# Table-weight gated MLP, attention heads, column-gated projection and ternary-weight MLP

A Trainium2 kernel in raw Bass, and a series of changes to it. Each change is traced through the code, then its result is given.

The kernel runs three blocks over 2,048 rows of 256 columns kept in `acc`: a front MLP whose weights are picked from a 16-entry table by four index bits, a block over 16 attention heads, and a back block with a gated projection and a squared-ReLU MLP on ternary weights. Most float32 operands are split into a float32r upper part and a remainder, so that TensorE sums several partial products in PSUM. ScalarE makes the upper parts, and the vector engine or GpSimd subtracts to get the remainders. Each engine runs its own instruction list, and counted semaphores such as `kv_done`, `ql_done` and `y_done` order every hand-over. Small rotating buffers (`cand`, `yt`, `h32`, the PSUM banks) are reused after waits that cover their last reader.

## The inputs

The reference program's inputs, by name, type and shape:

~~~text
L0_attn_resid_pre: float32 [2, 1024, 256]
L0_attn_W_Q: float32 [16, 256, 128]
L0_attn_W_K: float32 [16, 256, 128]
L0_attn_W_V: float32 [16, 256, 128]
L0_attn_W_O: float32 [16, 128, 256]
L0_attn_b_Q: float32 [16, 128]
L0_attn_b_K: float32 [16, 128]
L0_attn_b_V: float32 [16, 128]
L0_attn_b_O: float32 [256]
L0_ffn_lut: float32 [16]
L0_ffn_gate_idx: int32 [688, 256]
L0_ffn_up_idx: int32 [688, 256]
L0_ffn_down_idx: int32 [256, 688]
L1_attn_W_in: float32 [256, 768]
L1_attn_b_in: float32 [768]
L1_attn_W_out: float32 [256, 256]
L1_attn_b_out: float32 [256]
L1_attn_gamma: float32 [256]
L1_attn_beta: float32 [256]
L1_ffn_w_fc: float32 [640, 256]
L1_ffn_w_proj: float32 [256, 640]
~~~

## The kernel

This version passes the check below. Parts that the changes do not touch are left out, as marked.

~~~python
from contextlib import ExitStack
import concourse.bass as bass
from concourse import mybir
F32 = mybir.dt.float32
F32R = mybir.dt.float32r
I32 = mybir.dt.int32
ALU = mybir.AluOpType
ACT = mybir.ActivationFunctionType
AX = mybir.AxisListType
P = 128
B, S, D = 2, 1024, 256
T = B * S // P
KT = D // P
H, DH = 16, 128
CH = 512
EPS = 1e-5
SCALE = float(DH) ** -0.5
INTER = 688
IT = 6
ISIZE = [115] * 4 + [114] * 2
IOFF = [sum(ISIZE[:i]) for i in range(IT)]
LUT = 16
HID = 640
HT = HID // P
# ... lines 25 to 28 left out
    def __add__(self, d):
        return Unit(self.h, self.o + d)
    def exists(self):
        return not isinstance(self.h, int) or 0 <= 2 * self.h + self.o < 2 * H
    def count(self, n, k):
        return self.h * (2 * n) + (n * self.o + k)
# ... lines 35 to 38 left out
def wait(eng, sem, value):
    if not isinstance(value, int) or value > 0:
        eng.wait_ge(sem, value)
def split_products(pe, out, parts, **flags):
    n = len(parts)
    for i, (whi, wlo, xhi, xlo) in enumerate(parts):
        pe.matmul(out, whi, xhi, start=(i == 0), stop=False, **flags)
        pe.matmul(out, whi, xlo, start=False, stop=False, **flags)
        last = pe.matmul(out, wlo, xhi, start=False, stop=(i == n - 1), **flags)
    return last
def front_block(nc, x, idx, lut, b_o, ident_d, acc, xt_hi, xt_lo, ident):
    G = 4
    TG = T // G
    WG = KT * INTER
    WCOLS = 2 * WG + IT * D
    with ExitStack() as ctx:
        def sb(name, shape, dt=F32):
            return ctx.enter_context(nc.sbuf_tensor(name, shape, dt))
        def pb(name, shape):
            return ctx.enter_context(nc.psum_tensor(name, shape, F32))
        def sem(name):
            return ctx.enter_context(nc.semaphore(name))
# ... lines 61 to 93 left out
        xt_hi_done = sem("f_xt_hi_done")
        xt_lo_done = sem("f_xt_lo_done")
        bo_done = sem("f_bo_done")
        dlut_done = sem("f_dlut_done")
        bits_done = sem("f_bits_done")
        cand_done = sem("f_cand_done")
        sel_done = sem("f_sel_done")
        whi_done = sem("f_whi_done")
        wlo_done = sem("f_wlo_done")
        gate_done = sem("f_gate_done")
        up_done = sem("f_up_done")
        silu_done = sem("f_silu_done")
        h_done = sem("f_h_done")
        hhi_done = sem("f_hhi_done")
        hlo_done = sem("f_hlo_done")
        down_step = sem("f_down_step")
        acc_done = sem("f_acc_done")
        PIECES = [(o + i * n, n) for o, n in ((0, WG // 4), (WG, WG // 4), (2 * WG, IT * D // 4))
                  for i in range(4)]
        def candidate(m, j, cols):
            return cand[:, m % 2, j - 1, 0:cols] if j else chosen[:, m % 3, 0:cols]
        block = ctx.enter_context(nc.Block())
        @block.sync
        def _(sp):
            sp.dma_start(lut_sb[:, :], lut[0, :].partition_broadcast(P)).then_inc(lut_in, 16)
            x_v = x.rearrange("(g t p) d -> g p t d", p=P, t=TG)
            for g in range(G):
                sp.dma_start(acc[:, g * TG:(g + 1) * TG, :], x_v[g]).then_inc(x_in[g], 16)
            sp.dma_start(bo[:, :], b_o[0, :].partition_broadcast(P)).then_inc(bo_in, 16)
        @block.scalar
        def _(act):
            act.dma_start(ident[:, :], ident_d).then_inc(ident_in, 16)
            for i, (a, b) in enumerate(((0, WG), (WG, 2 * WG), (2 * WG, WCOLS))):
                act.dma_start(idx_sb[:, a:b], idx[:, a:b]).then_inc(idx_in[i], 16)
            for g in range(G):
                act.wait_ge(var_done, g + 1)
                act.activation(std[:, g * TG:(g + 1) * TG], veps[:, g * TG:(g + 1) * TG],
                               ACT.Sqrt).then_inc(std_done, 1)
            def xt_upper(n):
                g, kt = n // KT, n % KT
                act.wait_ge(xt_tr, n + 1)
                act.activation(xt_hi[:, kt, g * CH:(g + 1) * CH], gate[n % 2][:, :],
                               ACT.Copy).then_inc(xt_hi_done, 1)
            def candidates(m):
                cols = PIECES[m][1]
                act.wait_ge(bits_done, 4 * m + 1)
                if m >= 2:
                    act.wait_ge(sel_done, 7 * (m - 1))
                if m >= 3:
                    act.wait_ge(whi_done, m - 2)
                    act.wait_ge(wlo_done, m - 2)
                for j in range(LUT // 2):
                    act.activation(candidate(m, j, cols), bit[:, m % 2, 0, 0:cols], ACT.Identity,
                                   bias=lut_sb[:, 2 * j:2 * j + 1],
                                   scale=dlut[:, j:j + 1]).then_inc(cand_done, 1)
            act.wait_ge(dlut_done, 1)
            candidates(0)
            for m, (off, cols) in enumerate(PIECES):
                if m < G:
                    for kt in range(KT):
                        xt_upper(KT * m + kt)
                if m + 1 < len(PIECES):
                    candidates(m + 1)
                act.wait_ge(sel_done, 7 * (m + 1))
                act.activation(w_hi[:, off:off + cols], candidate(m, 0, cols),
                               ACT.Copy).then_inc(whi_done, 1)
            with act.Fori(0, G) as c:
                for i in range(IT):
                    m = ISIZE[i]
                    act.wait_ge(gate_done, c * IT + i + 1)
                    if i >= 2:
                        act.wait_ge(h_done, c * IT + i - 1)
                    act.activation(sg[0:m, i % 2, :], gate[i % 2][0:m, :],
                                   ACT.Silu).then_inc(silu_done, 1)
                    act.wait_ge(h_done, c * IT + i + 1)
                    act.activation(ht_hi[0:m, i, :], h32[0:m, i % 2, :],
                                   ACT.Copy).then_inc(hhi_done, 1)
        @block.gpsimd
        def _(pool):
            pool.wait_ge(bo_in, 16)
            for m, (off, cols) in enumerate(PIECES):
                if m < G:
                    pool.wait_ge(xn_done, m + 1)
                    t = acc[:, m * TG:(m + 1) * TG, :]
                    pool.tensor_tensor(t, t, bo[:, :].unsqueeze(1).to_broadcast([P, TG, D]),
                                       ALU.add).then_inc(bo_done, 1)
                pool.wait_ge(whi_done, m + 1)
                pool.tensor_tensor(w_lo[:, off:off + cols], candidate(m, 0, cols),
                                   w_hi[:, off:off + cols].bitcast(F32), ALU.subtract).then_inc(wlo_done, 1)
            with pool.Fori(0, G) as c:
                for i in range(IT):
                    m = ISIZE[i]
                    pool.wait_ge(hhi_done, c * IT + i + 1)
                    pool.tensor_tensor(ht_lo[0:m, i, :], h32[0:m, i % 2, :],
                                       ht_hi[0:m, i, :].bitcast(F32), ALU.subtract).then_inc(hlo_done, 1)
        @block.vector
        def _(dve):
            def bits(m):
                off, cols = PIECES[m]
                if m % 4 == 0:
                    dve.wait_ge(idx_in[m // 4], 16)
                if m >= 2:
                    dve.wait_ge(cand_done, 8 * (m - 1))
                    dve.wait_ge(sel_done, 7 * (m - 1))
                for b in range(4):
                    dve.tensor_scalar(bit[:, m % 2, b, 0:cols], idx_sb[:, off:off + cols], 1 << b, None,
                                       ALU.bitwise_and).then_inc(bits_done, 1)
            dve.wait_ge(lut_in, 16)
            dve.tensor_tensor(dlut[:, :], lut_sb[:, :].rearrange("p (j two) -> p j two", two=2)[:, :, 1],
                              lut_sb[:, :].rearrange("p (j two) -> p j two", two=2)[:, :, 0],
                              ALU.subtract).then_inc(dlut_done, 1)
            for g in range(G):
                ts = range(g * TG, (g + 1) * TG)
# ... lines 207 to 215 left out
                dve.tensor_scalar(veps[:, g * TG:(g + 1) * TG], mv[:, g * TG:(g + 1) * TG, 1], EPS, None,
                                  ALU.add).then_inc(var_done, 1)
            for g in range(G):
                dve.wait_ge(std_done, g + 1)
# ... lines 220 to 227 left out
            for m, (off, cols) in enumerate(PIECES):
                if m + 1 < len(PIECES):
                    bits(m + 1)
                for n in range(KT * m, KT * (m + 1) if m < G else 0):
                    g, kt = n // KT, n % KT
                    dve.wait_ge(xt_hi_done, n + 1)
                    dve.tensor_tensor(xt_lo[:, kt, g * CH:(g + 1) * CH], gate[n % 2][:, :],
                                      xt_hi[:, kt, g * CH:(g + 1) * CH].bitcast(F32),
                                      ALU.subtract).then_inc(xt_lo_done, 1)
                n = 7 * m
                for b, step in ((1, 1), (2, 2), (3, 4)):
                    for j in range(0, LUT // 2, 2 * step):
                        dve.wait_ge(bits_done, 4 * m + 4)
                        dve.wait_ge(cand_done, 8 * m + min(j + 2 * step, 8))
                        if b > 1:
                            dve.wait_ge(sel_done, 7 * m + (2, 4, 6)[n - 7 * m - 4])
                        dve.copy_predicated(candidate(m, j, cols), bit[:, m % 2, b, 0:cols],
                                            candidate(m, j + step, cols)).then_inc(sel_done, 1)
                        n += 1
            with dve.Fori(0, G) as c:
                for i in range(IT):
# ... lines 249 to 253 left out
                    dve.tensor_tensor(h32[0:m, i % 2, :], up[i % 2][0:m, :], sg[0:m, i % 2, :],
                                      ALU.mult).then_inc(h_done, 1)
                dve.wait_ge(hlo_done, c * IT + IT)
                dve.wait_ge(down_step, c * IT + IT)
                dve.wait_ge(bo_done, G)
                t = acc[:, bass.ds(c * TG, TG), :]
                dve.tensor_tensor(t, t, down[:, :, 0:D], ALU.add).then_inc(acc_done, 1)
        @block.tensor
        def _(pe):
            pe.wait_ge(ident_in, 16)
            for n in range(G * KT):
                g, kt = n // KT, n % KT
                pe.wait_ge(xn_done, g + 1)
                if n >= 2:
                    pe.wait_ge(xt_lo_done, n - 1)
                for t in range(TG):
                    last = pe.transpose(gate[n % 2][:, t * P:(t + 1) * P],
                                        xn[:, g * TG + t, kt * P:(kt + 1) * P], ident[:, :])
                last.then_inc(xt_tr, 1)
            pe.wait_ge(xt_lo_done, G * KT)
            wg_hi, wu_hi = (w_hi[:, o:o + WG].rearrange("p (k n) -> p k n", k=KT) for o in (0, WG))
            wg_lo, wu_lo = (w_lo[:, o:o + WG].rearrange("p (k n) -> p k n", k=KT) for o in (0, WG))
            wd_hi = w_hi[:, 2 * WG:WCOLS].rearrange("p (k n) -> p k n", k=IT)
            wd_lo = w_lo[:, 2 * WG:WCOLS].rearrange("p (k n) -> p k n", k=IT)
            pe.wait_ge(wlo_done, 8)
            def down_products(c, i):
                m = ISIZE[i]
                pe.wait_ge(hlo_done, c * IT + i + 1)
                for t in range(TG):
                    o = down[:, t, 0:D]
                    hi, lo = ht_hi[0:m, i, t * P:(t + 1) * P], ht_lo[0:m, i, t * P:(t + 1) * P]
                    pe.matmul(o, hi, wd_hi[0:m, i, :], start=(i == 0), stop=False)
                    pe.matmul(o, hi, wd_lo[0:m, i, :], start=False, stop=False)
                    last = pe.matmul(o, lo, wd_hi[0:m, i, :], start=False, stop=(i == IT - 1))
                last.then_inc(down_step, 1)
            with pe.Fori(0, G) as c:
                xs = [(xt_hi[:, kt, bass.ds(c * CH, CH)], xt_lo[:, kt, bass.ds(c * CH, CH)])
                      for kt in range(KT)]
                for i in range(IT):
                    cols = slice(IOFF[i], IOFF[i] + ISIZE[i])
                    if i >= 2:
                        pe.wait_ge(h_done, c * IT + i - 1)
                    split_products(pe, gate[i % 2][0:ISIZE[i], :],
                                   [(wg_hi[:, kt, cols], wg_lo[:, kt, cols], *xs[kt]) for kt in range(KT)]
                                   ).then_inc(gate_done, 1)
                    split_products(pe, up[i % 2][0:ISIZE[i], :],
                                   [(wu_hi[:, kt, cols], wu_lo[:, kt, cols], *xs[kt]) for kt in range(KT)]
                                   ).then_inc(up_done, 1)
                pe.wait_ge(wlo_done, len(PIECES))
                pe.wait_ge(acc_done, c)
                for i in range(IT):
                    down_products(c, i)
def heads_block(nc, w_qkv, w_o, tri_d, cos_d, sin_d, rec_rows, acc, xt_hi, xt_lo, ident):
    QT = S // P
    K0, Q0, K1, Q1, V0, V1 = range(6)
    KMAT, QMAT = 0, 1
    MQKV = KT * DH
    RAW = 3 * MQKV + 3
    LAG = 2
    TJ = [0, 1, 2, 3, 4, 6, 8, 10, 12]
    JOBS = [("proj", 1, K0), ("tr", -1, 8), ("tr", -1, 9),
# ... lines 315 to 321 left out
    with ExitStack() as ctx:
        def sb(name, shape, dt=F32):
            return ctx.enter_context(nc.sbuf_tensor(name, shape, dt))
        def sem(name):
            return ctx.enter_context(nc.semaphore(name))
# ... lines 327 to 354 left out
        scores = [ctx.enter_context(nc.psum_tensor(f"a_scores{i}", [P, S], F32)) for i in range(2)]
        banks = [ctx.enter_context(nc.psum_tensor(f"a_bank{i}", [P, CH], F32)) for i in range(4)]
# ... lines 357 to 424 left out
        def _(sp):
            def load_qkv(n):
                wait(sp, wlo_done, n * 2)
                sp.dma_start(raw[:, :], w_qkv[bass.ds(n, 1), :, :].rearrange("o p c -> p (o c)")
                             ).then_inc(raw_in, 16)
            def load_o(n):
                wait(sp, wolo_done, n)
                sp.dma_start(raw_o[:, :], w_o[bass.ds(n, 1), :, :].rearrange("o p c -> p (o c)")
                             ).then_inc(raw_o_in, 16)
            def spread(u, c):
                sp.wait_ge(rec_done, u.count(2, c + 1))
                sp.dma_start(rec_rows[c, :].rearrange("(t p) -> p t", p=P),
                             rec[:, c, :], allow_slow_non_contiguous=True).then_inc(rec_out, 16)
                sp.wait_ge(rec_out, u.count(32, 16 * c + 16))
                sp.dma_start(rec_bc[:, c, :], rec_rows[c, :].partition_broadcast(P)
                             ).then_inc(rec_in[c], 16)
            def slot(u):
                if (u + -1).exists():
                    spread(u + -1, 1)
                if u.o % 2 and u.has_head(2):
                    load_qkv(u.head(2))
                if not u.exists():
                    return
                if u.o % 2 == 0:
                    load_o(u.head())
                spread(u, 0)
            load_qkv(0)
            sp.dma_start(tri[:, :], tri_d).then_inc(tri_in, 16)
            sp.dma_start(cos[:, :], cos_d).then_inc(tables_in, 16)
            sp.dma_start(sin[:, :], sin_d).then_inc(tables_in, 16)
            slot(Unit(0, -1))
            slot(Unit(0, 0))
            slot(Unit(0, 1))
            with sp.Fori(1, H - 1) as h:
                slot(Unit(h, 0))
                slot(Unit(h, 1))
            slot(Unit(H - 1, 0))
            slot(Unit(H - 1, 1))
            slot(Unit(H, 0))
# ... lines 464 to 637 left out
                def rotate(m):
                    mat, c = (KMAT, QMAT)[m % 2], m // 2
                    dve.wait_ge(proj_done, n.count(6, m + 1))
                    dve.wait_ge(whi_done, n.head() * 2 + 2)
                    if m >= 2:
                        dve.wait_ge(qklo_done, n.count(4, m - 1))
                    elif u.exists():
                        dve.wait_ge(qklo_done, u.count(4, m + 3))
                    ps = place(u, "proj", 1, m)
                    r = slice(c * CH, (c + 1) * CH)
                    dve.scalar_tensor_tensor(out=rot_a[:, m % 2, :], in0=ps[:, :], scalar=bias[:, mat:mat + 1],
                                             in1=cos[:, r], op0=ALU.add, op1=ALU.mult)
                    for a, b in ((0, 64), (64, 0)):
                        last = dve.scalar_tensor_tensor(
                            out=rot_b[b:b + 64, m % 2, :], in0=ps[a:a + 64, :],
                            scalar=bias[a:a + 64, mat:mat + 1], in1=sin[a:a + 64, r],
                            op0=ALU.add, op1=ALU.mult)
                    last.then_inc(rot_done, 1)
# ... lines 656 to 831 left out
def back_block(nc, w_in_d, b_q_d, b_kv_d, w_out_d, b_out_d, gb_d, w_fc_d, w_proj_d, cos_d, sin_d, out,
               acc, xt_hi, xt_lo, ident):
    G = 4
    TG = T // G
    TB = S // P
    R = D // 4
    NW = HID * D
    with ExitStack() as ctx:
        def sb(name, shape, dt=F32):
            return ctx.enter_context(nc.sbuf_tensor(name, shape, dt))
        def pb(name, shape):
            return ctx.enter_context(nc.psum_tensor(name, shape, F32))
        def sem(name):
            return ctx.enter_context(nc.semaphore(name))
# ... lines 846 to 855 left out
        w_in_hi = sb("b_w_in_hi", [P, KT, 3 * D], F32R)
        w_in_lo = sb("b_w_in_lo", [P, KT, 3 * D], F32R)
        gb = sb("b_gb", [P, 2 * KT])
        b_q = sb("b_b_q", [P, KT])
        b_kv = sb("b_b_kv", [P, 2 * D])
        b_out = sb("b_b_out", [P, D])
        kv = sb("b_kv", [P, TB, 2 * D])
        rot = sb("b_rot", [P, 2, 2, TB, R])
        cos = sb("b_cos", [P, TB, R])
        sin = sb("b_sin", [P, TB, R])
        squares = sb("b_squares", [P, 2, TB])
        norms = sb("b_norms", [P, 2, TB])
        normp = sb("b_normp", [P, TB])
        inv = sb("b_inv", [P, TB])
        a_col = sb("b_a_col", [P, KT])
        w_out = sb("b_w_out", [P, KT, D])
        w_a = sb("b_w_a", [P, KT, D])
        w_a_hi = sb("b_w_a_hi", [P, KT, D], F32R)
        w_a_lo = sb("b_w_a_lo", [P, KT, D], F32R)
        w_raw = sb("b_w_raw", [P, 2, HT * D])
        w_ter = sb("b_w_ter", [P, 2, HT * D], F32R)
        wsum = sb("b_wsum", [P, 2])
        wmean = sb("b_wmean", [P, 2])
        thr = sb("b_thr", [P, 2])
        nthr = sb("b_nthr", [P, 2])
        ones = sb("b_ones", [P, P])
        r32 = sb("b_r32", [P, 2, CH])
        h32 = sb("b_h32", [P, 2, CH])
        ht_hi = sb("b_ht_hi", [P, HT, CH], F32R)
        ht_lo = sb("b_ht_lo", [P, HT, CH], F32R)
        trb = [pb(f"b_tr{i}", [P, CH]) for i in range(2)]
        kvb = [pb(f"b_kvb{i}", [P, CH]) for i in range(2)]
        qb = [pb(f"b_qb{i}", [P, CH]) for i in range(2)]
        small = pb("b_small", [P, CH])
        sqb = pb("b_sqb", [P, CH])
        w_in_in = sem("b_w_in_in")
        small_in = sem("b_small_in")
        w_raw_in = sem("b_w_raw_in")
        stat = sem("b_stat")
        var_done = sem("b_var_done")
        std_done = sem("b_std_done")
# ... lines 897 to 932 left out
        hl_done = sem("b_hl_done")
        y_done = sem("b_y_done")
        out_done = sem("b_out_done")
        stored = sem("b_stored")
        block = ctx.enter_context(nc.Block())
        out_v = out.rearrange("(g t p) d -> g p t d", p=P, t=TG)
        kvs = [kv, xn[:, :, :].rearrange("p (t two) d -> p t (two d)", two=2)]
        def rotate(eng, m, done, b):
            re, im = (kvs[b][:, :, m * D + i * R:m * D + (i + 1) * R] for i in (0, 1))
            base = 6 * b
            wait(eng, done, base)
            eng.tensor_tensor(rot[:, m, 0, :, :], re, cos[:, :, :], ALU.mult).then_inc(done, 1)
            eng.tensor_tensor(rot[:, m, 1, :, :], im, sin[:, :, :], ALU.mult).then_inc(done, 1)
            eng.wait_ge(done, base + 1)
            eng.tensor_tensor(re, re, sin[:, :, :], ALU.mult).then_inc(done, 1)
            eng.wait_ge(done, base + 2)
            eng.tensor_tensor(im, im, cos[:, :, :], ALU.mult).then_inc(done, 1)
            eng.wait_ge(done, base + 4)
            eng.tensor_tensor(im, im, re, ALU.add).then_inc(done, 1)
            eng.wait_ge(done, base + 5)
            eng.tensor_tensor(re, rot[:, m, 0, :, :], rot[:, m, 1, :, :], ALU.subtract).then_inc(done, 1)
        @block.sync
        def _(sp):
            sp.dma_start(w_raw[:, 0, :], w_fc_d).then_inc(w_raw_in, 16)
            sp.dma_start(w_raw[:, 1, :], w_proj_d).then_inc(w_raw_in, 16)
            sp.dma_start(w_in[:, :], w_in_d).then_inc(w_in_in, 16)
            sp.dma_start(gb[:, :], gb_d).then_inc(small_in, 16)
            sp.dma_start(b_q[:, :], b_q_d).then_inc(small_in, 16)
            sp.dma_start(b_kv[:, :], b_kv_d[0, :].partition_broadcast(P)).then_inc(small_in, 16)
            sp.dma_start(b_out[:, :], b_out_d[0, :].partition_broadcast(P)).then_inc(small_in, 16)
            sp.dma_start(cos[:, :, :], cos_d).then_inc(small_in, 16)
            sp.dma_start(sin[:, :, :], sin_d).then_inc(small_in, 16)
            sp.dma_start(w_out[:, :, :], w_out_d).then_inc(small_in, 16)
            for g in range(G):
                sp.wait_ge(out_done, 2 * g + 2)
                sp.dma_start(out_v[g], acc[:, g * TG:(g + 1) * TG, :]).then_inc(stored, 16)
            sp.wait_ge(stored, 16 * G)
        SMALL = 16 * 7
        fcb = trb + qb
        @block.scalar
        def _(act):
            def roots(which, g):
                act.wait_ge(var_done, G * which + g + 1)
                s = slice(g * TG, (g + 1) * TG)
                act.activation(std[:, which, s], veps[:, which, s], ACT.Sqrt).then_inc(std_done, 1)
            def upper(which, g, kt):
# ... lines 979 to 981 left out
                if which == 0:
                    act.activation(xt_hi[:, kt, r], trb[n % 2][:, :], ACT.Copy).then_inc(thi_done, 1)
                    return
                if g:
                    act.wait_ge(tlo_done, n - KT + 1)
                act.activation(yt[:, kt, :], trb[n % 2][:, :], ACT.Identity, bias=gb[:, KT + kt:KT + kt + 1],
                               scale=gb[:, kt:kt + 1]).then_inc(shift_done, 1)
                act.wait_ge(shift_done, KT * g + kt + 1)
                act.activation(yt_hi[:, kt, r], yt[:, kt, :], ACT.Copy).then_inc(thi_done, 1)
            for g in range(G):
                roots(0, g)
            act.wait_ge(w_in_in, 16)
            act.activation(w_in_hi[:, :, :], w_in[:, :].rearrange("p (k n) -> p k n", k=KT),
                           ACT.Copy).then_inc(wih_done, 1)
            for g in range(G):
                for kt in range(KT):
# ... lines 998 to 1000 left out
            for m in range(2):
                act.activation(ht_hi[:, :, :].rearrange("p a b -> p (a b)")[:, m * HT * D:(m + 1) * HT * D],
                               w_raw[:, m, :], ACT.Abs, accum_out=wsum[:, m:m + 1]).then_inc(wsum_done, 1)
            act.wait_ge(small_in, SMALL)
            for g in range(G):
                for kt in range(KT):
                    upper(1, g, kt)
            def weights_a_hi(b):
                act.wait_ge(wa_done, 2 * (b + 1))
                if b:
                    act.wait_ge(y_done, 4)
                act.activation(w_a_hi[:, :, :], w_a[:, :, :], ACT.Copy).then_inc(wah_done, 1)
            for g in range(G):
                for t in range(g * TG, (g + 1) * TG):
                    act.wait_ge(kv_done, t + 1)
                    for m in range(2):
                        if t or m:
                            act.wait_ge(sq_done, 2 * t + m)
                        act.activation(sqb[:, 0:D], kvs[t // TB][:, t % TB, m * D:(m + 1) * D], ACT.Square,
                                       accum_out=squares[:, m, t % TB:t % TB + 1]).then_inc(sq_done, 1)
                for half in range(KT):
                    n = KT * g + half
                    act.wait_ge(q_proj, n + 1)
                    if n >= 2:
                        act.wait_ge(ql_done, n - 1)
                    act.activation(yt[:, half, :], qb[half][:, :], ACT.Identity,
                                   bias=b_q[:, half:half + 1]).then_inc(q_done, 1)
                    act.wait_ge(q_done, n + 1)
                    act.wait_ge(q_proj, KT * (g + 1))
                    act.activation(yt_hi[:, half, g * CH:(g + 1) * CH], yt[:, half, :],
                                   ACT.Copy).then_inc(qh_done, 1)
                if g % 2:
                    act.wait_ge(sq_done, 2 * (g + 1) * TG)
                    wait(act, inv_done, g // 2)
                    act.activation(norms[:, :, :], squares[:, :, :], ACT.Sqrt).then_inc(norms_done, 1)
                if g == 3:
                    weights_a_hi(0)
            def relu(n):
                act.wait_ge(fc_done, n + 1)
                act.wait_ge(wmean_done, 1)
                if n >= 2:
                    act.wait_ge(h_done, n - 1)
                act.activation(r32[:, n % 2, :], fcb[n % 4][:, :], ACT.Relu,
                               scale=wmean[:, 0:1]).then_inc(relu_done, 1)
            def hidden_upper(n):
                act.wait_ge(h_done, n + 1)
                wait(act, y_done, 2 * (n // HT))
                act.activation(ht_hi[:, n % HT, :], h32[:, n % 2, :], ACT.Copy).then_inc(hh_done, 1)
            relu(0)
            for n in range(G * HT):
                if n + 1 < G * HT:
                    relu(n + 1)
                if n == 2 * HT:
                    weights_a_hi(1)
                hidden_upper(n)
        @block.gpsimd
        def _(pool):
            pool.memset(ones[:, :], 1.0).then_inc(ones_done, 1)
            pool.wait_ge(wih_done, 1)
            pool.tensor_tensor(w_in_lo[:, :, :], w_in[:, :].rearrange("p (k n) -> p k n", k=KT),
                               w_in_hi[:, :, :].bitcast(F32), ALU.subtract).then_inc(wil_done, 1)
            pool.wait_ge(small_in, SMALL)
            for g in range(G):
                t = acc[:, g * TG:(g + 1) * TG, :]
                pool.wait_ge(norm1, g + 1)
                pool.tensor_tensor(t, t, xn[:, g * TG:(g + 1) * TG, :], ALU.add).then_inc(res_done, 1)
                pool.wait_ge(res_done, 2 * g + 1)
                pool.tensor_tensor(t, t, b_out[:, :].unsqueeze(1).to_broadcast([P, TG, D]),
                                   ALU.add).then_inc(res_done, 1)
            for b in range(B):
                pool.wait_ge(sq_done, 2 * TB * (b + 1))
                rotate(pool, 1, rotv, b)
            for b in range(B):
                pool.wait_ge(wah_done, b + 1)
                pool.tensor_tensor(w_a_lo[:, :, :], w_a[:, :, :], w_a_hi[:, :, :].bitcast(F32),
                                   ALU.subtract).then_inc(wal_done, 1)
                for n in range(2 * HT * b, 2 * HT * (b + 1)):
                    pool.wait_ge(hh_done, n + 1)
                    pool.tensor_tensor(ht_lo[:, n % HT, :], h32[:, n % 2, :],
                                       ht_hi[:, n % HT, :].bitcast(F32), ALU.subtract).then_inc(hl_done, 1)
        @block.vector
        def _(dve):
            def statistics(which, g, src):
                ts = range(g * TG, (g + 1) * TG)
                base = 2 * (G * which + g)
                for t in ts:
# ... lines 1087 to 1094 left out
                dve.tensor_scalar(veps[:, which, s], mv[:, which, s, 1], EPS, None,
                                  ALU.add).then_inc(var_done, 1)
            def normalise(which, g, src, done):
                s = slice(g * TG, (g + 1) * TG)
# ... lines 1099 to 1105 left out
            def lower(which, g, kt):
# ... lines 1107 to 1109 left out
                if which == 0:
                    dve.tensor_tensor(xt_lo[:, kt, r], trb[n % 2][:, :], xt_hi[:, kt, r].bitcast(F32),
                                      ALU.subtract).then_inc(tlo_done, 1)
                else:
                    dve.tensor_tensor(yt_lo[:, kt, r], yt[:, kt, :], yt_hi[:, kt, r].bitcast(F32),
                                      ALU.subtract).then_inc(tlo_done, 1)
            for g in range(G):
                statistics(0, g, acc)
# ... lines 1118 to 1132 left out
            def ternary_weights():
                dve.wait_ge(wtot_done, 1)
                dve.tensor_scalar(wmean[:, :], small[:, 0:2], 1.0 / NW, 1e-5, ALU.mult,
                                  ALU.max).then_inc(wmean_done, 1)
                dve.wait_ge(wmean_done, 1)
                dve.tensor_scalar(thr[:, :], wmean[:, :], 0.7, None, ALU.mult)
                dve.tensor_scalar(nthr[:, :], wmean[:, :], -0.7, None, ALU.mult).then_inc(tern, 1)
                dve.wait_ge(tern, 1)
                neg = ht_lo[:, :, :].rearrange("p a b -> p (a b)")
                for m in range(2):
                    s = slice(m * HT * D, (m + 1) * HT * D)
                    dve.tensor_scalar(neg[:, s], w_raw[:, m, :], nthr[:, m:m + 1], None,
                                      ALU.is_lt).then_inc(tern, 1)
                    dve.wait_ge(tern, 2 * m + 2)
                    dve.scalar_tensor_tensor(out=w_ter[:, m, :], in0=w_raw[:, m, :], scalar=thr[:, m:m + 1],
                                             in1=neg[:, s].bitcast(F32), op0=ALU.is_gt,
                                             op1=ALU.subtract).then_inc(tern, 1)
            def gated_weights(b):
                dve.wait_ge(a_done, b + 1)
                dve.tensor_scalar(a_col[:, :], small[:, 4 + KT * b:4 + KT * (b + 1)], 0.5, 0.5, ALU.mult,
                                  ALU.add).then_inc(acol_done, 1)
                dve.wait_ge(acol_done, b + 1)
                if b:
                    dve.wait_ge(wal_done, b)
                for half in range(KT):
                    dve.tensor_scalar(w_a[:, half, :], w_out[:, half, :], a_col[:, half:half + 1], None,
                                      ALU.mult).then_inc(wa_done, 1)
            def inverse_norms(b):
                dve.wait_ge(norms_done, b + 1)
                wait(dve, a_done, b)
                dve.tensor_tensor(normp[:, :], norms[:, 0, :], norms[:, 1, :],
                                  ALU.mult).then_inc(inv_done, 1)
                dve.wait_ge(inv_done, 2 * b + 1)
                dve.reciprocal(inv[:, :], normp[:, :]).then_inc(inv_done, 1)
            def products(b):
                dve.wait_ge(rotv, 6 * b + 6)
                dve.wait_ge(rotk, 6 * b + 6)
                dve.tensor_tensor(kvs[b][:, :, 0:D], kvs[b][:, :, 0:D], kvs[b][:, :, D:2 * D],
                                  ALU.mult).then_inc(prod_done, 1)
            dve.wait_ge(small_in, SMALL)
            for g in range(G):
                if g == 2:
                    dve.wait_ge(tr_done, 2 * KT * G)
                    dve.wait_ge(res_done, 2 * G)
                for t in range(g * TG, (g + 1) * TG):
                    dve.wait_ge(kv_proj, t + 1)
                    dve.tensor_tensor(kvs[t // TB][:, t % TB, :], kvb[t % 2][:, :], b_kv[:, :],
                                      ALU.add).then_inc(kv_done, 1)
                for half in range(KT):
                    n = KT * g + half
                    dve.wait_ge(qh_done, n + 1)
                    r = slice(g * CH, (g + 1) * CH)
                    dve.tensor_tensor(yt_lo[:, half, r], yt[:, half, :], yt_hi[:, half, r].bitcast(F32),
                                      ALU.subtract).then_inc(ql_done, 1)
                if g == 0:
                    ternary_weights()
                if g % 2:
                    dve.wait_ge(sq_done, 2 * TB * (g // 2 + 1))
                    rotate(dve, 0, rotk, g // 2)
                if g == 1:
                    inverse_norms(0)
                if g == 2:
                    products(0)
            gated_weights(0)
            inverse_norms(1)
            def hidden(n):
                dve.wait_ge(relu_done, n + 1)
                if n >= 2:
                    dve.wait_ge(hl_done, n - 1)
                dve.scalar_tensor_tensor(out=h32[:, n % 2, :], in0=r32[:, n % 2, :],
                                         scalar=wmean[:, 1:2], in1=r32[:, n % 2, :],
                                         op0=ALU.mult, op1=ALU.mult).then_inc(h_done, 1)
            def add_output(n):
                dve.wait_ge(y_done, n + 1)
                dve.wait_ge(res_done, 2 * G)
                t = acc[:, 2 * n:2 * n + 2, :]
                dve.tensor_tensor(t, t, kvb[n % 2][:, :].rearrange("p (t n) -> p t n", t=2),
                                  ALU.add).then_inc(out_done, 1)
            for n in range(G * HT):
                if n == HT:
                    products(1)
                if n == 2 * HT:
                    gated_weights(1)
                hidden(n)
                if n >= HT and n % HT == 1:
                    for k in range(2):
                        add_output(2 * (n // HT - 1) + k)
            for k in range(2):
                add_output(2 * (G - 1) + k)
        @block.tensor
        def _(pe):
            for which, done in ((0, norm1), (1, norm2)):
                for g in range(G):
                    pe.wait_ge(done, g + 1)
                    for kt in range(KT):
                        n = KT * (G * which + g) + kt
                        if n >= 2:
                            pe.wait_ge(tlo_done, n - 1)
                        for t in range(TG):
                            last = pe.transpose(trb[n % 2][:, t * P:(t + 1) * P],
                                                xn[:, g * TG + t, kt * P:(kt + 1) * P], ident[:, :])
                        last.then_inc(tr_done, 1)
            def column_gate(b):
                pe.wait_ge(prod_done, b + 1)
                pe.wait_ge(inv_done, 2 * b + 2)
                if b == 0:
                    pe.wait_ge(wmean_done, 1)
                for half in range(KT):
                    for t in range(TB):
                        last = pe.matmul(small[:, 4 + KT * b + half:5 + KT * b + half],
                                         kvs[b][:, t, half * P:(half + 1) * P], inv[:, t:t + 1],
                                         start=(t == 0), stop=(t == TB - 1))
                last.then_inc(a_done, 1)
            pe.wait_ge(wil_done, 1)
            for g in range(G):
                pe.wait_ge(tlo_done, KT * (G + g + 1))
                for t in range(g * TG, (g + 1) * TG):
                    if t >= 2:
                        pe.wait_ge(kv_done, t - 1)
                    r = slice(t * P, (t + 1) * P)
                    split_products(pe, kvb[t % 2][:, :],
                                   [(yt_hi[:, kt, r], yt_lo[:, kt, r], w_in_hi[:, kt, D:3 * D],
                                     w_in_lo[:, kt, D:3 * D]) for kt in range(KT)]).then_inc(kv_proj, 1)
                for half in range(KT):
                    n = KT * g + half
                    if n >= 2:
                        pe.wait_ge(q_done, n - 1)
# ... lines 1260 to 1269 left out
            w_proj = w_ter[:, 1, :].rearrange("p (k n) -> p k n", k=HT)
            def hidden(n):
                g, i = n // HT, n % HT
                r = slice(g * CH, (g + 1) * CH)
                if n >= 4:
                    pe.wait_ge(relu_done, n - 3)
                for kt in range(KT):
                    w = w_fc[:, kt, i * P:(i + 1) * P]
                    pe.matmul(fcb[n % 4][:, :], w, xt_hi[:, kt, r], start=(kt == 0), stop=False)
                    last = pe.matmul(fcb[n % 4][:, :], w, xt_lo[:, kt, r], start=False,
                                     stop=(kt == KT - 1))
                last.then_inc(fc_done, 1)
            def outputs(g):
                pe.wait_ge(wal_done, g // 2 + 1)
                pe.wait_ge(ql_done, KT * (g + 1))
                for k in range(2):
                    if g:
                        pe.wait_ge(out_done, 2 * g + k - 1)
                    for i in range(2):
# ... lines 1289 to 1293 left out
                            pe.matmul(o, yt_hi[:, half, r], w_a_lo[:, half, :], start=False, stop=False)
                            pe.matmul(o, yt_lo[:, half, r], w_a_hi[:, half, :], start=False, stop=False)
                        if t == 0:
                            pe.wait_ge(hl_done, HT * (g + 1))
                        for j in range(HT):
                            s = slice(t * P, (t + 1) * P)
                            pe.matmul(o, ht_hi[:, j, s], w_proj[:, j, :], start=False, stop=False)
                            last = pe.matmul(o, ht_lo[:, j, s], w_proj[:, j, :], start=False,
                                             stop=(j == HT - 1))
                    last.then_inc(y_done, 1)
            pe.wait_ge(tern, 5)
            pe.wait_ge(kv_done, T)
            pe.wait_ge(q_done, KT * G)
            column_gate(0)
            for n in range(HT):
                hidden(n)
            for g in range(G):
                if g + 1 < G:
                    for i in range(HT - 1):
                        hidden(HT * (g + 1) + i)
                outputs(g)
                if g + 1 < G:
                    hidden(HT * (g + 1) + HT - 1)
                if g == 0:
                    column_gate(1)
def build(nc, x, w_qkv, w_o, b_o, lut, idx, w_in, b_q, b_kv, w_out, b_out, gb, w_fc, w_proj,
          ident_d, tri_d, cos_t, sin_t, cos_r, sin_r, out):
    rec_rows = nc.dram_tensor("rec_rows", [2, CH], F32, kind="Internal").ap()
    with ExitStack() as ctx:
        def sb(name, shape, dt=F32):
            return ctx.enter_context(nc.sbuf_tensor(name, shape, dt))
        acc = sb("acc", [P, T, D])
        xt_hi = sb("xt_hi", [P, KT, B * S], F32R)
        xt_lo = sb("xt_lo", [P, KT, B * S], F32R)
        ident = sb("ident", [P, P])
        front_block(nc, x, idx, lut, b_o, ident_d, acc, xt_hi, xt_lo, ident)
        heads_block(nc, w_qkv, w_o, tri_d, cos_t, sin_t, rec_rows, acc, xt_hi, xt_lo, ident)
        back_block(nc, w_in, b_q, b_kv, w_out, b_out, gb, w_fc, w_proj, cos_r, sin_r, out,
                   acc, xt_hi, xt_lo, ident)
def kernel(**inputs):
# ... lines 1334 to 1387 left out
    for name, v in arrays.items():
        args.append(nc.dram_tensor(name, v.shape, _mybir.dt.from_np(v.dtype), kind="ExternalInput").ap())
    out = nc.dram_tensor("out", (B * S, D), F32, kind="ExternalOutput").ap()
# ... lines 1391 to 1394 left out
~~~

## The check

Each version is built for the chip and then run in the instruction-level simulator with its race detector on. The run must end, and the outputs must be finite and agree with the reference within bounds. A version can fail by a data race (a PSUM bank conflict among them), a semaphore race, a deadlock, NaN or inf, wrong values, a read of memory that it has not written, or a refusal by the build. The simulator fills memory that was never written with NaN and refuses most reads of bytes that still belong to an earlier tile.

## Change 1, to the kernel above

~~~diff
--- before.py
+++ after.py
@@ -859,7 +859,6 @@
         b_q = sb("b_b_q", [P, KT])
         b_kv = sb("b_b_kv", [P, 2 * D])
         b_out = sb("b_b_out", [P, D])
-        kv = sb("b_kv", [P, TB, 2 * D])
         rot = sb("b_rot", [P, 2, 2, TB, R])
         cos = sb("b_cos", [P, TB, R])
         sin = sb("b_sin", [P, TB, R])
@@ -872,7 +871,6 @@
         w_a = sb("b_w_a", [P, KT, D])
         w_a_hi = sb("b_w_a_hi", [P, KT, D], F32R)
         w_a_lo = sb("b_w_a_lo", [P, KT, D], F32R)
-        w_raw = sb("b_w_raw", [P, 2, HT * D])
         w_ter = sb("b_w_ter", [P, 2, HT * D], F32R)
         wsum = sb("b_wsum", [P, 2])
         wmean = sb("b_wmean", [P, 2])
@@ -883,6 +881,11 @@
         h32 = sb("b_h32", [P, 2, CH])
         ht_hi = sb("b_ht_hi", [P, HT, CH], F32R)
         ht_lo = sb("b_ht_lo", [P, HT, CH], F32R)
+        with nc.sbuf_tensor("b_kv", [P, TB, 2 * D], F32) as kv, \
+                nc.sbuf_tensor("b_w_raw", [P, 2, HT * D], F32) as w_raw:
+            pass
+        hts_hi = [ht_hi, sb("b_ht_hi1", [P, HT, CH], F32R)]
+        hts_lo = [ht_lo, sb("b_ht_lo1", [P, HT, CH], F32R)]
         trb = [pb(f"b_tr{i}", [P, CH]) for i in range(2)]
         kvb = [pb(f"b_kvb{i}", [P, CH]) for i in range(2)]
         qb = [pb(f"b_qb{i}", [P, CH]) for i in range(2)]
@@ -936,6 +939,7 @@
         stored = sem("b_stored")
         block = ctx.enter_context(nc.Block())
         out_v = out.rearrange("(g t p) d -> g p t d", p=P, t=TG)
+        kv_banks, fcb = kvb + trb, trb + qb
         kvs = [kv, xn[:, :, :].rearrange("p (t two) d -> p t (two d)", two=2)]
         def rotate(eng, m, done, b):
             re, im = (kvs[b][:, :, m * D + i * R:m * D + (i + 1) * R] for i in (0, 1))
@@ -968,7 +972,6 @@
                 sp.dma_start(out_v[g], acc[:, g * TG:(g + 1) * TG, :]).then_inc(stored, 16)
             sp.wait_ge(stored, 16 * G)
         SMALL = 16 * 7
-        fcb = trb + qb
         @block.scalar
         def _(act):
             def roots(which, g):
@@ -1044,13 +1047,15 @@
                                scale=wmean[:, 0:1]).then_inc(relu_done, 1)
             def hidden_upper(n):
                 act.wait_ge(h_done, n + 1)
-                wait(act, y_done, 2 * (n // HT))
-                act.activation(ht_hi[:, n % HT, :], h32[:, n % 2, :], ACT.Copy).then_inc(hh_done, 1)
+                wait(act, y_done, 2 * (n // HT - 1))
+                if n == HT:
+                    act.wait_ge(a_done, 1)
+                act.activation(hts_hi[n // HT % 2][:, n % HT, :], h32[:, n % 2, :], ACT.Copy).then_inc(hh_done, 1)
             relu(0)
             for n in range(G * HT):
                 if n + 1 < G * HT:
                     relu(n + 1)
-                if n == 2 * HT:
+                if n == 2 * HT + 2:
                     weights_a_hi(1)
                 hidden_upper(n)
         @block.gpsimd
@@ -1070,14 +1075,19 @@
             for b in range(B):
                 pool.wait_ge(sq_done, 2 * TB * (b + 1))
                 rotate(pool, 1, rotv, b)
-            for b in range(B):
+            def gated_lower(b):
                 pool.wait_ge(wah_done, b + 1)
                 pool.tensor_tensor(w_a_lo[:, :, :], w_a[:, :, :], w_a_hi[:, :, :].bitcast(F32),
                                    ALU.subtract).then_inc(wal_done, 1)
-                for n in range(2 * HT * b, 2 * HT * (b + 1)):
-                    pool.wait_ge(hh_done, n + 1)
-                    pool.tensor_tensor(ht_lo[:, n % HT, :], h32[:, n % 2, :],
-                                       ht_hi[:, n % HT, :].bitcast(F32), ALU.subtract).then_inc(hl_done, 1)
+            gated_lower(0)
+            pool.wait_ge(tern, 5)
+            for n in range(G * HT):
+                if n == 2 * HT + 2:
+                    gated_lower(1)
+                pool.wait_ge(hh_done, n + 1)
+                g = n // HT % 2
+                pool.tensor_tensor(hts_lo[g][:, n % HT, :], h32[:, n % 2, :],
+                                   hts_hi[g][:, n % HT, :].bitcast(F32), ALU.subtract).then_inc(hl_done, 1)
         @block.vector
         def _(dve):
             def statistics(which, g, src):
@@ -1176,7 +1186,7 @@
                     dve.wait_ge(res_done, 2 * G)
                 for t in range(g * TG, (g + 1) * TG):
                     dve.wait_ge(kv_proj, t + 1)
-                    dve.tensor_tensor(kvs[t // TB][:, t % TB, :], kvb[t % 2][:, :], b_kv[:, :],
+                    dve.tensor_tensor(kvs[t // TB][:, t % TB, :], kv_banks[t % 4][:, :], b_kv[:, :],
                                       ALU.add).then_inc(kv_done, 1)
                 for half in range(KT):
                     n = KT * g + half
@@ -1214,7 +1224,7 @@
                 if n == 2 * HT:
                     gated_weights(1)
                 hidden(n)
-                if n >= HT and n % HT == 1:
+                if n >= HT and n % HT == HT - 1:
                     for k in range(2):
                         add_output(2 * (n // HT - 1) + k)
             for k in range(2):
@@ -1247,10 +1257,12 @@
             for g in range(G):
                 pe.wait_ge(tlo_done, KT * (G + g + 1))
                 for t in range(g * TG, (g + 1) * TG):
-                    if t >= 2:
-                        pe.wait_ge(kv_done, t - 1)
+                    if t >= 4:
+                        pe.wait_ge(kv_done, t - 3)
+                    elif t == 2:
+                        pe.wait_ge(tlo_done, 2 * KT * G)
                     r = slice(t * P, (t + 1) * P)
-                    split_products(pe, kvb[t % 2][:, :],
+                    split_products(pe, kv_banks[t % 4][:, :],
                                    [(yt_hi[:, kt, r], yt_lo[:, kt, r], w_in_hi[:, kt, D:3 * D],
                                      w_in_lo[:, kt, D:3 * D]) for kt in range(KT)]).then_inc(kv_proj, 1)
                 for half in range(KT):
@@ -1297,8 +1309,8 @@
                             pe.wait_ge(hl_done, HT * (g + 1))
                         for j in range(HT):
                             s = slice(t * P, (t + 1) * P)
-                            pe.matmul(o, ht_hi[:, j, s], w_proj[:, j, :], start=False, stop=False)
-                            last = pe.matmul(o, ht_lo[:, j, s], w_proj[:, j, :], start=False,
+                            pe.matmul(o, hts_hi[g % 2][:, j, s], w_proj[:, j, :], start=False, stop=False)
+                            last = pe.matmul(o, hts_lo[g % 2][:, j, s], w_proj[:, j, :], start=False,
                                              stop=(j == HT - 1))
                     last.then_inc(y_done, 1)
             pe.wait_ge(tern, 5)
~~~

The change lays second hidden-half buffers `hts_hi[1]` and `hts_lo[1]` over the space of `kv` and `w_raw`, rotates the K/V projection over four PSUM banks, and shifts several waits and call points. Two things are to be checked: whether every access to `kv` and `w_raw` finishes before the second buffers are written, and whether `trb` is free when the projection first writes it through `kv_banks`.

Per partition `kv` holds 16,384 bytes, `w_raw` 10,240 and each second buffer 10,240. `hts_hi[1]` thus lies over `kv` alone, and `hts_lo[1]` over the rest of `kv` and the head of `w_raw`. ScalarE first writes `hts_hi[1]` behind `act.wait_ge(a_done, 1)`. `column_gate(0)`, the last reader of `kv`, raises that count on its last matmul, behind `prod_done`, `rotv`, `rotk` and `sq_done`; the Trainium skill's "TensorE: Matmul & The Clock Gate" has matmuls complete in program order. GpSimd writes `hts_lo[1]` behind `hh_done` 6 and `tern` 5, the last `w_raw` read. Group g reuses its buffer after `y_done` 2(g − 1). At `n == 2 * HT + 2`, `y_done` 4 needs `hl_done` 10 and `out_done` 2, which n = 9 supplies.

`trb` first serves the projection at `t == 2`, behind `tlo_done` 16, every `lower` call. Each takes the upper half that ScalarE made from `trb`, and none stands in the vector engine's group loop. From `t >= 4`, `kv_done` t − 3 covers the addition that read the same bank four tiles earlier.

Verdict: it passes the check.

Result: the version passed the check.

## Change 2, on top of change 1

~~~diff
--- before.py
+++ after.py
@@ -97,6 +97,7 @@
         dlut_done = sem("f_dlut_done")
         bits_done = sem("f_bits_done")
         cand_done = sem("f_cand_done")
+        pcand_done = sem("f_pcand_done")
         sel_done = sem("f_sel_done")
         whi_done = sem("f_whi_done")
         wlo_done = sem("f_wlo_done")
@@ -110,6 +111,7 @@
         acc_done = sem("f_acc_done")
         PIECES = [(o + i * n, n) for o, n in ((0, WG // 4), (WG, WG // 4), (2 * WG, IT * D // 4))
                   for i in range(4)]
+        ACT_CANDS = 6
         def candidate(m, j, cols):
             return cand[:, m % 2, j - 1, 0:cols] if j else chosen[:, m % 3, 0:cols]
         block = ctx.enter_context(nc.Block())
@@ -142,7 +144,7 @@
                 if m >= 3:
                     act.wait_ge(whi_done, m - 2)
                     act.wait_ge(wlo_done, m - 2)
-                for j in range(LUT // 2):
+                for j in range(ACT_CANDS):
                     act.activation(candidate(m, j, cols), bit[:, m % 2, 0, 0:cols], ACT.Identity,
                                    bias=lut_sb[:, 2 * j:2 * j + 1],
                                    scale=dlut[:, j:j + 1]).then_inc(cand_done, 1)
@@ -170,13 +172,25 @@
                                    ACT.Copy).then_inc(hhi_done, 1)
         @block.gpsimd
         def _(pool):
+            def candidates(m):
+                cols = PIECES[m][1]
+                pool.wait_ge(bits_done, 4 * m + 1)
+                if m >= 2:
+                    pool.wait_ge(sel_done, 7 * (m - 1))
+                for j in range(ACT_CANDS, LUT // 2):
+                    pool.tensor_scalar(candidate(m, j, cols), bit[:, m % 2, 0, 0:cols], dlut[:, j:j + 1],
+                                       lut_sb[:, 2 * j:2 * j + 1], ALU.mult, ALU.add).then_inc(pcand_done, 1)
+            pool.wait_ge(dlut_done, 1)
             pool.wait_ge(bo_in, 16)
+            candidates(0)
             for m, (off, cols) in enumerate(PIECES):
                 if m < G:
                     pool.wait_ge(xn_done, m + 1)
                     t = acc[:, m * TG:(m + 1) * TG, :]
                     pool.tensor_tensor(t, t, bo[:, :].unsqueeze(1).to_broadcast([P, TG, D]),
                                        ALU.add).then_inc(bo_done, 1)
+                if m + 1 < len(PIECES):
+                    candidates(m + 1)
                 pool.wait_ge(whi_done, m + 1)
                 pool.tensor_tensor(w_lo[:, off:off + cols], candidate(m, 0, cols),
                                    w_hi[:, off:off + cols].bitcast(F32), ALU.subtract).then_inc(wlo_done, 1)
@@ -193,7 +207,8 @@
                 if m % 4 == 0:
                     dve.wait_ge(idx_in[m // 4], 16)
                 if m >= 2:
-                    dve.wait_ge(cand_done, 8 * (m - 1))
+                    dve.wait_ge(cand_done, ACT_CANDS * (m - 1))
+                    dve.wait_ge(pcand_done, (LUT // 2 - ACT_CANDS) * (m - 1))
                     dve.wait_ge(sel_done, 7 * (m - 1))
                 for b in range(4):
                     dve.tensor_scalar(bit[:, m % 2, b, 0:cols], idx_sb[:, off:off + cols], 1 << b, None,
@@ -238,7 +253,9 @@
                 for b, step in ((1, 1), (2, 2), (3, 4)):
                     for j in range(0, LUT // 2, 2 * step):
                         dve.wait_ge(bits_done, 4 * m + 4)
-                        dve.wait_ge(cand_done, 8 * m + min(j + 2 * step, 8))
+                        dve.wait_ge(cand_done, ACT_CANDS * m + min(j + 2 * step, ACT_CANDS))
+                        if j + 2 * step > ACT_CANDS:
+                            dve.wait_ge(pcand_done, (LUT // 2 - ACT_CANDS) * (m + 1))
                         if b > 1:
                             dve.wait_ge(sel_done, 7 * m + (2, 4, 6)[n - 7 * m - 4])
                         dve.copy_predicated(candidate(m, j, cols), bit[:, m % 2, b, 0:cols],
@@ -1167,6 +1184,12 @@
                 for half in range(KT):
                     dve.tensor_scalar(w_a[:, half, :], w_out[:, half, :], a_col[:, half:half + 1], None,
                                       ALU.mult).then_inc(wa_done, 1)
+            def q_lower(g):
+                for half in range(KT):
+                    dve.wait_ge(qh_done, KT * g + half + 1)
+                    r = slice(g * CH, (g + 1) * CH)
+                    dve.tensor_tensor(yt_lo[:, half, r], yt[:, half, :], yt_hi[:, half, r].bitcast(F32),
+                                      ALU.subtract).then_inc(ql_done, 1)
             def inverse_norms(b):
                 dve.wait_ge(norms_done, b + 1)
                 wait(dve, a_done, b)
@@ -1316,16 +1339,15 @@
             pe.wait_ge(tern, 5)
             pe.wait_ge(kv_done, T)
             pe.wait_ge(q_done, KT * G)
+            for n in range(4):
+                hidden(n)
             column_gate(0)
-            for n in range(HT):
-                hidden(n)
+            hidden(4)
             for g in range(G):
                 if g + 1 < G:
-                    for i in range(HT - 1):
+                    for i in range(HT):
                         hidden(HT * (g + 1) + i)
                 outputs(g)
-                if g + 1 < G:
-                    hidden(HT * (g + 1) + HT - 1)
                 if g == 0:
                     column_gate(1)
 def build(nc, x, w_qkv, w_o, b_o, lut, idx, w_in, b_q, b_kv, w_out, b_out, gb, w_fc, w_proj,
~~~

The change moves two of each piece's eight candidates to GpSimd under `pcand_done`, issues four `hidden` calls ahead of `column_gate(0)` and all of a group's `hidden` calls ahead of `outputs`, and defines `q_lower`. Two things are to be checked: whether `pcand_done` orders GpSimd's candidates against `bits` and `copy_predicated`, and whether the new TensorE order leaves every `relu_done` and `a_done` wait reachable.

GpSimd writes candidates 6 and 7, two `pcand_done` increments per piece, after `bits_done` 4m + 1 and `sel_done` 7(m − 1), the 4 + 2 + 1 selections of each piece through m − 2, the slot's last user. `bits(m)` rewrites a plane only after `cand_done` 6(m − 1) and `pcand_done` 2(m − 1). `copy_predicated` waits for `pcand_done` 2(m + 1) whenever `j + 2 * step > ACT_CANDS`, which covers every copy that touches candidate 6 or 7. GpSimd computes piece m + 1 ahead of its `whi_done` m + 1 wait and needs only 7m selections there, so no circle forms.

On TensorE, `hidden(0)` to `hidden(3)` carry no `relu_done` wait. ScalarE reaches `relu(0)` behind `weights_a_hi(0)`, hence behind `a_done` 1, and `column_gate(0)` precedes `hidden(4)`. Ahead of `outputs(g)` the last call, `hidden(5g + 9)`, awaits `relu_done` 5g + 6. Everything before `relu(5g + 5)` asks for at most `y_done` 2g, raised by outputs already issued. `a_done` 2 follows `outputs(0)`, which needs `wal_done` 1, `ql_done` 2 and `hl_done` 5.

Verdict: it passes the check.

Result: the version passed the check.

## Change 3, on top of change 1

~~~diff
--- before.py
+++ after.py
@@ -1167,6 +1167,12 @@
                 for half in range(KT):
                     dve.tensor_scalar(w_a[:, half, :], w_out[:, half, :], a_col[:, half:half + 1], None,
                                       ALU.mult).then_inc(wa_done, 1)
+            def q_lower(g):
+                for half in range(KT):
+                    dve.wait_ge(qh_done, KT * g + half + 1)
+                    r = slice(g * CH, (g + 1) * CH)
+                    dve.tensor_tensor(yt_lo[:, half, r], yt[:, half, :], yt_hi[:, half, r].bitcast(F32),
+                                      ALU.subtract).then_inc(ql_done, 1)
             def inverse_norms(b):
                 dve.wait_ge(norms_done, b + 1)
                 wait(dve, a_done, b)
@@ -1316,16 +1322,15 @@
             pe.wait_ge(tern, 5)
             pe.wait_ge(kv_done, T)
             pe.wait_ge(q_done, KT * G)
+            for n in range(4):
+                hidden(n)
             column_gate(0)
-            for n in range(HT):
-                hidden(n)
+            hidden(4)
             for g in range(G):
                 if g + 1 < G:
-                    for i in range(HT - 1):
+                    for i in range(HT):
                         hidden(HT * (g + 1) + i)
                 outputs(g)
-                if g + 1 < G:
-                    hidden(HT * (g + 1) + HT - 1)
                 if g == 0:
                     column_gate(1)
 def build(nc, x, w_qkv, w_o, b_o, lut, idx, w_in, b_q, b_kv, w_out, b_out, gb, w_fc, w_proj,
~~~

The change issues `hidden(0)` to `hidden(3)` before `column_gate(0)`, issues all five `hidden` calls of the next group before `outputs(g)`, and defines `q_lower` without calling it. Two things are to be checked: whether the `relu_done` wait of each earlier `hidden` call can be met before `outputs(g)` runs, and whether the `fcb` banks are free when the first four calls write them.

`hidden(n)` waits for `relu_done` n − 3 only when `n >= 4`. ScalarE's `relu(0)` stands behind `weights_a_hi(0)`, hence behind `wa_done` 2 and `a_done` 1. `column_gate(0)` follows the four calls without a wait and precedes `hidden(4)`; its `prod_done`, `inv_done` and `wmean_done` counts come from the vector engine's group loop.

Ahead of `outputs(0)`, `hidden(9)` awaits `relu_done` 6; `relu(5)` needs `fc_done` 6 and `h_done` 4, and no `y_done`. Ahead of `outputs(1)`, `hidden(14)` awaits `relu_done` 11; `relu(10)` needs `h_done` 9, still without `y_done`. Ahead of `outputs(2)`, `hidden(19)` awaits `relu_done` 16, behind `y_done` 2 in `hidden_upper(10)` and `y_done` 4 in `weights_a_hi(1)`, both raised by outputs issued earlier. `column_gate(1)` gives `a_done` 2 ahead of `hidden(10)`.

`fcb` is `trb + qb`. The last readers of `trb` are K/V additions, counted by `kv_done`; those of `qb` are Identity activations, counted by `q_done`. TensorE waits for 16 and 8 of them before `hidden(0)`, so all four banks are free.

Verdict: it passes the check.

Result: the version passed the check.

## Change 4, on top of change 3

~~~diff
--- before.py
+++ after.py
@@ -97,6 +97,7 @@
         dlut_done = sem("f_dlut_done")
         bits_done = sem("f_bits_done")
         cand_done = sem("f_cand_done")
+        pcand_done = sem("f_pcand_done")
         sel_done = sem("f_sel_done")
         whi_done = sem("f_whi_done")
         wlo_done = sem("f_wlo_done")
@@ -110,6 +111,7 @@
         acc_done = sem("f_acc_done")
         PIECES = [(o + i * n, n) for o, n in ((0, WG // 4), (WG, WG // 4), (2 * WG, IT * D // 4))
                   for i in range(4)]
+        ACT_CANDS = 6
         def candidate(m, j, cols):
             return cand[:, m % 2, j - 1, 0:cols] if j else chosen[:, m % 3, 0:cols]
         block = ctx.enter_context(nc.Block())
@@ -142,7 +144,7 @@
                 if m >= 3:
                     act.wait_ge(whi_done, m - 2)
                     act.wait_ge(wlo_done, m - 2)
-                for j in range(LUT // 2):
+                for j in range(ACT_CANDS):
                     act.activation(candidate(m, j, cols), bit[:, m % 2, 0, 0:cols], ACT.Identity,
                                    bias=lut_sb[:, 2 * j:2 * j + 1],
                                    scale=dlut[:, j:j + 1]).then_inc(cand_done, 1)
@@ -193,7 +195,8 @@
                 if m % 4 == 0:
                     dve.wait_ge(idx_in[m // 4], 16)
                 if m >= 2:
-                    dve.wait_ge(cand_done, 8 * (m - 1))
+                    dve.wait_ge(cand_done, ACT_CANDS * (m - 1))
+                    dve.wait_ge(pcand_done, (LUT // 2 - ACT_CANDS) * (m - 1))
                     dve.wait_ge(sel_done, 7 * (m - 1))
                 for b in range(4):
                     dve.tensor_scalar(bit[:, m % 2, b, 0:cols], idx_sb[:, off:off + cols], 1 << b, None,
@@ -238,7 +241,9 @@
                 for b, step in ((1, 1), (2, 2), (3, 4)):
                     for j in range(0, LUT // 2, 2 * step):
                         dve.wait_ge(bits_done, 4 * m + 4)
-                        dve.wait_ge(cand_done, 8 * m + min(j + 2 * step, 8))
+                        dve.wait_ge(cand_done, ACT_CANDS * m + min(j + 2 * step, ACT_CANDS))
+                        if j + 2 * step > ACT_CANDS:
+                            dve.wait_ge(pcand_done, (LUT // 2 - ACT_CANDS) * (m + 1))
                         if b > 1:
                             dve.wait_ge(sel_done, 7 * m + (2, 4, 6)[n - 7 * m - 4])
                         dve.copy_predicated(candidate(m, j, cols), bit[:, m % 2, b, 0:cols],
@@ -1194,12 +1199,8 @@
                     dve.wait_ge(kv_proj, t + 1)
                     dve.tensor_tensor(kvs[t // TB][:, t % TB, :], kv_banks[t % 4][:, :], b_kv[:, :],
                                       ALU.add).then_inc(kv_done, 1)
-                for half in range(KT):
-                    n = KT * g + half
-                    dve.wait_ge(qh_done, n + 1)
-                    r = slice(g * CH, (g + 1) * CH)
-                    dve.tensor_tensor(yt_lo[:, half, r], yt[:, half, :], yt_hi[:, half, r].bitcast(F32),
-                                      ALU.subtract).then_inc(ql_done, 1)
+                    if g and t % TG == 1:
+                        q_lower(g - 1)
                 if g == 0:
                     ternary_weights()
                 if g % 2:
@@ -1209,6 +1210,7 @@
                     inverse_norms(0)
                 if g == 2:
                     products(0)
+            q_lower(G - 1)
             gated_weights(0)
             inverse_norms(1)
             def hidden(n):
~~~

The change cuts ScalarE's candidate loop to `ACT_CANDS`, adds `pcand_done` with vector waits on it, and replaces the inline `yt_lo` subtraction by deferred `q_lower` calls. Two things are to be checked: whether `q_lower(g - 1)` frees `yt` before ScalarE's `ql_done` waits need it, and whether candidates 6 and 7 are written and `pcand_done` raised to the awaited counts.

In group g ≥ 1 ScalarE's Identity waits for `ql_done` 2g − 1 and 2g. `q_lower(g - 1)` raises both after additions 4g and 4g + 1, and itself needs only `qh_done` 2g − 1 and 2g from ScalarE's previous group. `q_lower(G - 1)` needs `qh_done` 8, raised before ScalarE enters `weights_a_hi(0)`. The `yt` slots are freed in time.

In the front block ScalarE's loop now writes candidates 0 to 5. GpSimd's list is unchanged: per piece an addition, for the first four, and the `w_lo` subtraction. The added lines wait on `pcand_done` and none raises it, so it stays 0. At m = 0 the vector engine issues `bits(1)`, two `xt_lo` subtractions and the copies for j = 0, 2, 4, bringing `sel_done` to 3. At j = 6 it awaits `pcand_done` 2 and stops. ScalarE awaits `sel_done` 7, so `whi_done` stays 0; GpSimd awaits `whi_done` 1; TensorE, with `xt_lo_done` at 2, stops at n = 4 on 3. Candidates 6 and 7 are also never written, but the wait stands ahead of that read.

Verdict: it deadlocks.

Result: the version deadlocked.

~~~text
DeadlockException: Deadlock detected!
simulate(): machine quiescent with 29 timeline(s) still parked — deadlock:
  core 0 I-1154: parked on SemWait { wait: SyncWait { sync_type: semaphore, id: 97, ant_name: Some("barrier_Pool_Activation_PE_DVE_SP_release"), wait_mode: sem_ge_imm, wait_value: Some(1), wait_reg: None }, receive_overhead_ns: 0 }
  core 0 I-280: parked on SemWait { wait: SyncWait { sync_type: semaphore, id: 124, ant_name: Some("f_whi_done"), wait_mode: sem_ge_imm, wait_value: Some(1), wait_reg: None }, receive_overhead_ns: 35 }
  core 0 I-282: parked on DeviceAcquire { device: Engine { engine: Pool, component: WAIT_STAGE }, role: OTHER, parts: DeviceParts { mask: 65535, mode: 0 } }
[cut]
~~~

## Change 5, on top of change 2

~~~diff
--- before.py
+++ after.py
@@ -189,8 +189,6 @@
                     t = acc[:, m * TG:(m + 1) * TG, :]
                     pool.tensor_tensor(t, t, bo[:, :].unsqueeze(1).to_broadcast([P, TG, D]),
                                        ALU.add).then_inc(bo_done, 1)
-                if m + 1 < len(PIECES):
-                    candidates(m + 1)
                 pool.wait_ge(whi_done, m + 1)
                 pool.tensor_tensor(w_lo[:, off:off + cols], candidate(m, 0, cols),
                                    w_hi[:, off:off + cols].bitcast(F32), ALU.subtract).then_inc(wlo_done, 1)
@@ -1211,12 +1209,8 @@
                     dve.wait_ge(kv_proj, t + 1)
                     dve.tensor_tensor(kvs[t // TB][:, t % TB, :], kv_banks[t % 4][:, :], b_kv[:, :],
                                       ALU.add).then_inc(kv_done, 1)
-                for half in range(KT):
-                    n = KT * g + half
-                    dve.wait_ge(qh_done, n + 1)
-                    r = slice(g * CH, (g + 1) * CH)
-                    dve.tensor_tensor(yt_lo[:, half, r], yt[:, half, :], yt_hi[:, half, r].bitcast(F32),
-                                      ALU.subtract).then_inc(ql_done, 1)
+                    if g and t % TG == 1:
+                        q_lower(g - 1)
                 if g == 0:
                     ternary_weights()
                 if g % 2:
@@ -1226,6 +1220,7 @@
                     inverse_norms(0)
                 if g == 2:
                     products(0)
+            q_lower(G - 1)
             gated_weights(0)
             inverse_norms(1)
             def hidden(n):
~~~

The change removes the `candidates(m + 1)` call from GpSimd's piece loop, keeping `candidates(0)`, and replaces the inline `yt_lo` subtraction with `q_lower` calls deferred into the next group. Two things are to be checked: whether `pcand_done` reaches the count that the vector engine awaits for every piece, and whether each `q_lower` runs before ScalarE needs its `ql_done` increments to reuse `yt`.

`candidates(0)` is GpSimd's only call now, and its loop runs j = 6, 7, so `pcand_done` ends at 2. The vector engine awaits 2(m + 1). At m = 0 that is 2: all seven selections run, ScalarE passes `sel_done` 7, and `whi_done` becomes 1. At m = 1 `bits(2)` asks for `cand_done` 6, `pcand_done` 2 and `sel_done` 7, all present. The copies for j = 0, 2, 4 bring `sel_done` to 10. At j = 6 the wait is `pcand_done` 4, and the vector engine stops.

ScalarE has issued `candidates(2)` and awaits `sel_done` 14. `whi_done` stays 1, so GpSimd stops at `whi_done` 2, and its remaining lines raise no `pcand_done` anyway. TensorE, with `xt_lo_done` at 4, stops at n = 6 on 5. Candidates 6 and 7 of piece 1 are also unwritten, but the wait stands ahead of their read.

In the back block `q_lower(g - 1)` raises `ql_done` 2g − 1 and 2g after addition 4g + 1 and needs only `qh_done` of group g − 1, so `yt` would be freed in time. The front block never ends.

Verdict: it deadlocks.

Result: the version deadlocked.

~~~text
DeadlockException: Deadlock detected!
simulate(): machine quiescent with 29 timeline(s) still parked — deadlock:
  core 0 I-106: parked on SemWait { wait: SyncWait { sync_type: semaphore, id: 123, ant_name: Some("f_sel_done"), wait_mode: sem_ge_imm, wait_value: Some(14), wait_reg: None }, receive_overhead_ns: 8 }
  core 0 I-108: parked on DeviceAcquire { device: Engine { engine: Activation, component: WAIT_STAGE }, role: OTHER, parts: DeviceParts { mask: 65535, mode: 0 } }
  core 0 I-110: parked on DeviceAcquire { device: Engine { engine: Activation, component: WAIT_STAGE }, role: OTHER, parts: DeviceParts { mask: 65535, mode: 0 } }
  core 0 I-113: parked on DeviceAcquire { device: Engine { engine: Activation, component: WAIT_STAGE }, role: OTHER, parts: DeviceParts { mask: 65535, mode: 0 } }
[cut]
~~~

## Change 6, on top of change 1

~~~diff
--- before.py
+++ after.py
@@ -1309,8 +1309,8 @@
                             pe.wait_ge(hl_done, HT * (g + 1))
                         for j in range(HT):
                             s = slice(t * P, (t + 1) * P)
-                            pe.matmul(o, hts_hi[g % 2][:, j, s], w_proj[:, j, :], start=False, stop=False)
-                            last = pe.matmul(o, hts_lo[g % 2][:, j, s], w_proj[:, j, :], start=False,
+                            pe.matmul(o, ht_hi[:, j, s], w_proj[:, j, :], start=False, stop=False)
+                            last = pe.matmul(o, ht_lo[:, j, s], w_proj[:, j, :], start=False,
                                              stop=(j == HT - 1))
                     last.then_inc(y_done, 1)
             pe.wait_ge(tern, 5)
~~~

The change makes the second-layer matmuls in `outputs` read `ht_hi` and `ht_lo` for every group instead of `hts_hi[g % 2]` and `hts_lo[g % 2]`. Two things are to be checked: whether the `y_done` wait in `hidden_upper` keeps `ht_hi` from being rewritten while `outputs` reads it, and whether the buffers read for group `g` are those that `hidden_upper` and GpSimd filled for it.

`hidden_upper(n)` writes `hts_hi[n // HT % 2]`, so `ht_hi` is written for n = 0 to 4 and again from n = 10. The second round waits for `y_done` 2, raised by `outputs(0)`. That protects `ht_hi` for the reads of group 0 only. `outputs(1)` now reads `ht_hi` too, behind `hl_done` 10. GpSimd raises that count after `hh_done` 10, so it carries ScalarE's work through `hidden_upper(9)`; TensorE's `relu_done` 10 in `hidden(13)` reaches no further. Once `column_gate(1)` lets the vector engine run `hidden(10)`, and TensorE's `hidden(11)` lets ScalarE pass `relu(11)`, `hidden_upper(10)` can write `ht_hi[:, 0, :]`, while TensorE goes through `hidden(12)` and `hidden(13)` into `outputs(1)`. Neither side waits for the other, so the first `ht_hi` matmul of `outputs(1)` races with that write.

The buffers do not match either. Group 1 was filled into `hts_hi[1]` and `hts_lo[1]`, which no matmul reads any more, so `outputs(1)` would combine another group's hidden values with its own rows. That second fault would show only in the outputs; the unordered read comes first, as the matmul executes.

Verdict: it fails with a data race.

Result: the version failed with a data race.

~~~text
RaceCondition: Single-core race (core 0)
READ(b_ht_hi) without proper synchronization with prior op WRITE(b_ht_hi) which is Activation instruction #1433, but this READ is only synchronized with Activation instructions through #1431.
Prior Instruction I-5090 : ACT Activation wait:S[b_y_done]>=2 out=[dt.float32r@b_ht_hi_set:[[2560, 128], [1, 512]]] in=[dt.float32@b_h32_set:[[1024, 128], [1, 512]], 0, 1, 0] func=ActivationFunctionType.Copy  update:S[b_hh_done]++1
Current Instruction I-6065 :  PE Matmult wait:S[b_hl_done]>=10 out=[dt.float32@b_kvb0_set:[[512, 128], [1, 256]]] in=[dt.float32r@b_w_ter_set+1280:[[2560, 128], [1, 256]], dt.float32r@b_ht_hi_set:[[2560, 128], [1, 128]]] start_tensor_calc=False stop_tensor_calc=False tile_size=(128, 128) tile_position=(0, 0) 
~~~
